# A change to a kernel

A Trainium2 kernel in raw Bass. Each change is traced through the code before it is run; then its result is given, and at the end why.

## The inputs

The reference program's inputs, by name, type and shape:

~~~text
x: float32 [3125, 64]
src: int32 [100000]
dst: int32 [100000]
edge_attr_32: float32 [100000, 32]
L1_gnn_We: float32 [32, 64]
L1_gnn_be: float32 [64]
L1_gnn_W1: float32 [64, 64]
L1_gnn_b1: float32 [64]
L1_gnn_gamma: float32 [64]
L1_gnn_beta: float32 [64]
L1_gnn_W2: float32 [64, 64]
L1_gnn_b2: float32 [64]
L2_gnn_W: float32 [64, 64]
L2_gnn_b: float32 [64]
L2_gnn_Wr: float32 [64, 64]
L2_gnn_br: float32 [64]
L3_gnn_W: float32 [64, 256]
L3_gnn_att_src: float32 [1, 4, 64]
L3_gnn_att_dst: float32 [1, 4, 64]
L3_gnn_bias: float32 [64]
~~~

## The kernel

This version passes the check below. Parts that the changes do not touch are left out, as marked.

~~~python
from contextlib import ExitStack
import concourse.bass as bass
from concourse import mybir
ALU = mybir.AluOpType
ACT = mybir.ActivationFunctionType
AX = mybir.AxisListType.X
F32 = mybir.dt.float32
F16 = mybir.dt.float16
BF16 = mybir.dt.bfloat16
I32 = mybir.dt.int32
P = 128
LO = 2048.0
# ... lines 13 to 15 left out
    def add(self, ins):
        ins.then_inc(self.sem, 1)
        self.n += 1
        return ins
    def here(self):
        self.eng.wait_ge(self.sem, self.base + self.n)
# ... lines 22 to 26 left out
def gnn_kernel(nc, x, dst, edges, We, be, W1, b1, gamma, beta, W2, b2, Wl, bl, Wr, br, Wg, att_s, att_d, bias_g, out):
    N, D = out.shape
# ... lines 29 to 43 left out
    H = att_s.shape[1]
# ... lines 45 to 50 left out
    XS = 256.0
    S1 = D + 1
# ... lines 53 to 59 left out
    NG = 5
    NT = T // NG
# ... lines 62 to 65 left out
    SEED = float(0x5F3759DF)
# ... lines 67 to 84 left out
    with ExitStack() as ctx:
# ... lines 86 to 160 left out
        F = sb("F", [P, T, 4 * S1], F16)
        FN = sb("FN", [P, T, 2 * S1], F16)
# ... lines 163 to 165 left out
        r1 = sb("r1", [P, NG, 2 * S1], F32)
# ... lines 167 to 173 left out
        rd = sb("rd", [P, NG], F32)
# ... lines 175 to 178 left out
        acc = xs
# ... lines 180 to 270 left out
        s_v3 = sem("s_v3")
# ... lines 272 to 310 left out
        def pairs_of(t0):
            return F[:, t0:t0 + NT, :].rearrange("p t (e l c) -> p (t e) l c", e=2, l=2)
        def unit(h, b, t):
            return (h * NG + b) * T + t
        TURN = {}
        for h_ in range(H):
            for b_ in range(NG):
                for j_ in range(NT):
                    TURN[h_, b_, j_] = (h_ * NG + b_) * NT + j_
        def before(h, b, j):
            mine = TURN[h, b, j]
            same = [n_ for (h_, b_, j_), n_ in TURN.items() if BANKS[b_][j_] == BANKS[b][j] and n_ < mine]
# ... lines 323 to 400 left out
        s_F = sem("s_F")
        s_post = sem("s_post")
        s_nad = sem("s_nad")
        s_M = sem("s_M")
        s_Mu = sem("s_Mu")
# ... lines 406 to 408 left out
        s_ring = sem("s_ring")
# ... lines 410 to 424 left out
        s_fhi = sem("s_fhi")
# ... lines 426 to 443 left out
        def _(sp):
# ... lines 445 to 465 left out
            for o_, i_ in ((w2[0:D, :], W2),
                           (w2[D:S1, :], b2[None, :]), (wlr[:, 0:D], Wl), (wlr[:, D:2 * D], Wr), (wg[0:D], Wg.rearrange("k (h d) -> k h d", h=H)),
                           (wg[D:P], Wg.rearrange("k (h d) -> k h d", h=H)),
                           (biases[:, 0], bl[None, :].to_broadcast([P, D])), (biases[:, 1], br[None, :].to_broadcast([P, D])),
                           (biases[:, 2], bias_g[None, :].to_broadcast([P, D]))):
# ... lines 471 to 479 left out
            for e, a_ in enumerate((att_s, att_d)):
                sp.dma_start(att[:, e], a_.to_broadcast([P, H, D])).then_inc(s_att, 16)
# ... lines 482 to 518 left out
            with sp.Else():
                sp.wait_ge(s_rowsout, 16)
                for blk in range(1, H * NG):
                    if blk >= 2:
                        sp.wait_ge(s_M, (blk - 1) * T)
                    else:
                        sp.wait_ge(s_whl, 1)
                    b_ = blk % NG
                    sp.dma_start(nadS[blk % 2], minus_dram[blk // NG:blk // NG + 1, b_ * NG * P:(b_ + 1) * NG * P].to_broadcast([P, NG * P])).then_inc(s_nadl[blk % 2], 16)
            for b in range(NG):
                t0 = b * NT
                sp.wait_ge(s_fin, b + 1)
                if b == NG - 1:
                    sp.dma_start(out[t0 * P:(t0 + FRONT) * P, :].rearrange("(t p) d -> p t d", p=P), acc[:, t0:t0 + FRONT, :]).then_inc(s_out, 16)
                    sp.wait_ge(s_end, 1)
                    sp.dma_start(out[(t0 + FRONT) * P:(T - 1) * P, :].rearrange("(t p) d -> p t d", p=P), acc[:, t0 + FRONT:T - 1, :]).then_inc(s_out, 16)
                    sp.wait_ge(s_end, 2)
                    sp.dma_start(out[(T - 1) * P:N, :], acc[0:LAST, T - 1, :]).then_inc(s_out, 16)
                else:
                    sp.dma_start(out[t0 * P:(t0 + NT) * P, :].rearrange("(t p) d -> p t d", p=P), acc[:, t0:t0 + NT, :]).then_inc(s_out, 16)
            sp.wait_ge(s_out, 16 * (NG + 2))
        @block.gpsimd
        def _(pool):
# ... lines 542 to 561 left out
            def side(kk, b):
# ... lines 563 to 565 left out
                pool.tensor_tensor(xc[:, b % 2, 0:n, :], xs[:, t0:t0 + n, :], nrm[:, 3, t0:t0 + n, None].to_broadcast([P, n, D]), ALU.mult).then_inc(s_xc, 1)
# ... lines 567 to 598 left out
            for b, (t0, n) in enumerate(BL):
# ... lines 600 to 606 left out
                pool.tensor_tensor(xc[:, b % 2, 0:n, :], xs[:, t0:t0 + n, :], biases[:, 0:1, :].to_broadcast([P, n, D]), ALU.add).then_inc(s_g, 1)
                pool.wait_ge(s_g, b + 2)
                pool.tensor_tensor(xc[:, b % 2, 0:n, :], xc[:, b % 2, 0:n, :], biases[:, 1:2, :].to_broadcast([P, n, D]), ALU.add).then_inc(s_xc, 1)
# ... lines 610 to 632 left out
        def _(act):
# ... lines 634 to 647 left out
            def positions(i, k):
                par = k % 2
                act.wait_ge(s_ki, i * 2 + (k + 1))
                act.activation(pl2[:, par], ki[:, 1, :, :, None].to_broadcast([P, WG, K, 2]), ACT.Copy).then_inc(s_pl, 1)
# ... lines 652 to 655 left out
            def low_attrs(i, k, u):
                w0, w1_ = HALVES[u]
                act.wait_ge(s_dif, i * 4 + (k * 2 + u + 1))
                act.activation(eahl[:, w0 * K:w1_ * K, DE:2 * DE], attrs(k % 2, w0, w1_), ACT.Copy, scale=LO).then_inc(s_lo, 1)
# ... lines 660 to 692 left out
            act.activation(w1[D:P, :], w1[D:P, :], ACT.Copy, scale=1.0 / LO).then_inc(s_wes, 1)
            act.activation(weS[DE:2 * DE, :], weS[DE:2 * DE, :], ACT.Copy, scale=1.0 / LO).then_inc(s_wes, 1)
# ... lines 695 to 701 left out
            def low(kk, b, extra=0):
                t0, n = BL[b]
                act.wait_ge(s_agg, kk * NB + (b + 1))
                if isinstance(kk, int) and kk >= 10:
                    if b >= 2 and kk == 12:
                        act.wait_ge(s_o, b - 1)
                    elif kk == 11 and b < 2:
# ... lines 709 to 713 left out
                act.activation(plo[:, b % 2, 0:n, :], bank[:, b, 0:n * 2 * D].rearrange("p (t c) -> p t c", c=2 * D)[:, :, D:2 * D], ACT.Copy, scale=1.0 / LO).then_inc(s_plo, 1)
# ... lines 715 to 747 left out
                act.activation(eaT[0:D, t0 * P:(t0 + n) * P], eaT[0:D, t0 * P:(t0 + n) * P], ACT.Relu, bias=bnv[:, 5:6], scale=bnv[:, 4:5]).then_inc(s_relu, 1)
            def root2(b):
                n = BL[b][1]
                act.wait_ge(s_var, NB + b + 1)
                act.activation(dev2(b)[:, 0:n], mv2(b)[:, 0:n, 1], ACT.Sqrt, bias=eps_c[:]).then_inc(s_sd, 1)
            def applied(b):
                t0, n = BL[b]
                act.wait_ge(s_rs, b + 1)
                for j in range(n):
                    last = act.activation(xs[:, t0 + j, :], sum2(b)[:, j, :], ACT.Identity, bias=shift2(b)[:, j:j + 1], scale=inv2(b)[:, j:j + 1])
                last.then_inc(s_ap, 1)
            for b in range(3):
                relu(b)
            root2(0)
            for b in range(NB):
                if b + 3 < NB:
                    relu(b + 3)
                if b + 1 < NB:
                    root2(b + 1)
                applied(b)
            for b in range(NB):
                low(11, b)
            def l2_take(b):
                n = BL[b][1]
                act.wait_ge(s_m7, b + 1)
                act.activation(zT[:, b % 2, 0:n * P], bank[:, 7, 0:n * P], ACT.Copy).then_inc(s_oT, 1)
            def high_x(b):
                t0, n = BL[b]
                act.wait_ge(s_x3, b + 1)
                act.activation(V[:, b % 2, 0:n, :], xs[:, t0:t0 + n, :], ACT.Copy, scale=LO).then_inc(s_xh, 1)
                act.activation(GH[:, 1, t0:t0 + n, 0:D], xs[:, t0:t0 + n, :], ACT.Copy).then_inc(s_xh, 1)
            def turned(b):
                t0, n = BL[b]
                act.wait_ge(s_xt, b + 1)
                act.activation(xT[:, t0 * P:(t0 + n) * P], bank[:, b, 0:n * P], ACT.Copy).then_inc(s_xT, 1)
            def high_f(h, g):
                gi = h * NG + g
                t0 = g * NT
                act.wait_ge(s_vx, gi + 1)
                if h:
                    act.wait_ge(s_Mu, unit(h - 1, NG - 1, t0 + NT - 1) + 1)
                act.activation(pairs_of(t0)[:, :, 0, :], Vx[gi % 2].rearrange("p t e c -> p (t e) c"), ACT.Copy, scale=1.0 / LO).then_inc(s_fhi, 1)
            def copy_nad():
                act.wait_ge(s_nad, 1)
                act.activation(nadS[0], pnad0, ACT.Copy).then_inc(s_nads, 1)
            for b in range(NB + 4):
                if b < NB:
                    low(12, b)
                if 1 <= b <= NB:
                    l2_take(b - 1)
                if 2 <= b < NB + 2:
                    root(2 * NB + b - 2, BL[b - 2][1])
                if 3 <= b < NB + 3:
                    high_x(b - 3)
                if b >= 4:
                    turned(b - 4)
                if b == 8:
                    copy_nad()
            act.activation(small[0:1, 61:62], onesP[0:1, :], ACT.Exp)
            act.wait_ge(s_arg, 1)
            act.activation(ex[:], ex[:], ACT.Exp, scale=1.0 / XS).then_inc(s_exp, 1)
            act.activation(small[0:1, 62:63], onesP[0:1, :], ACT.Sigmoid)
            high_f(0, 0)
            act.wait_ge(s_flag3, 1)
            dense3 = act.value_load(flag[0:1, 1:2], min_val=0, max_val=1)
            with act.If(dense3 == 1):
                def take(h, b):
                    act.wait_ge(s_Mu, unit(h, b, T - 1) + 1)
                    act.wait_ge(s_post, h * NG + b)
                    for j in range(NT):
                        t = b * NT + j
                        act.activation(r1[:, j], bank[:, BANKS[b][j], 0:2 * S1], ACT.Identity, scale=ex[:, 1, h, t:t + 1]).then_inc(s_c2, 1)
                for h in range(H):
                    for b in range(NG):
                        blk = h * NG + b
                        if blk:
                            act.wait_ge(s_nadl[blk % 2], 16 * ((blk + 1) // 2))
                        else:
                            act.wait_ge(s_nads, 1)
                        for t in range(T):
# ... lines 828 to 837 stand in the diff
                                if mi >= RB:
                                    act.wait_ge(s_Mu, mi - RB + 1)
                                    if unit_of(mi - RB) in APART:
                                        act.wait_ge(s_N, APART[unit_of(mi - RB)] + 1)
                                act.activation(Mr[:, mi % RB, :], nadS[blk % 2], ACT.Sigmoid, bias=steep[:, h, t:t + 1], scale=-STEEP / XS).then_inc(s_step, 1)
                act.activation(small[0:1, 63:64], onesP[0:1, :], ACT.Sqrt)
                act.wait_ge(s_post, H * NG - 1)
                for j in range(NT):
                    t = (NG - 1) * NT + j
                    act.wait_ge(s_Mu, unit(H - 1, NG - 1, T - LATE) + j + 1)
                    act.activation(r1[:, j], bank[:, BANKS[NG - 1][j], 0:2 * S1], ACT.Identity, scale=ex[:, 1, H - 1, t:t + 1]).then_inc(s_c2, 1)
                for part_, (a_, z_) in enumerate(((0, FRONT), (FRONT, NT))):
                    act.wait_ge(s_var, 3 * NB + part_ + 1)
                    act.activation(sd[:, a_:z_], mv[:, a_:z_, 1], ACT.Sqrt, bias=eps_c[:]).then_inc(s_sd, 1)
                act.wait_ge(s_rs, NB + 1)
                for j in range(FRONT):
                    t = (NG - 1) * NT + j
                    last = act.activation(acc[:, t, :], acc[:, t, :], ACT.Identity, bias=small[:, 40 + j:41 + j], scale=small[:, 32 + j:33 + j])
                last.then_inc(s_fin, 1)
            with act.Else():
                act.wait_ge(g_wa, 1)
                act.activation(g_ws[:, 2], g_ws[:, 1], ACT.Exp).then_inc(g_we, 1)
                with act.Fori(0, H) as h:
                    with act.Fori(0, GC) as ch:
                        act.wait_ge(g_wa, h * GC + (ch + 2))
                        act.activation(g_w[0:GE, 3 * H:4 * H], g_w[0:GE, 2 * H:3 * H], ACT.Exp).then_inc(g_we, 1)
                for b in range(NG):
                    root(3 * NB + b, NT)
        @block.vector
        def _(v):
            c = Count(v, s_v)
            c.add(v.memset(bound[:, 0:1], 0.0))
            c.add(v.memset(dsts[0:1, 0:ROW].bitcast(F32), 0.0))
            c.add(v.memset(jump[:, :, ROW:ROW + 1], float(ROW)))
            for k in range(8):
                c.here()
                c.add(v.tensor_scalar(bound[:, 2 ** k:2 ** (k + 1)], bound[:, 0:2 ** k], float(W * 2 ** k), None, ALU.add))
            c.here()
            v.sem_inc(s_bound, 1)
            v.wait_ge(s_wlo, 1)
            c.add(v.tensor_copy(wlo[:], bank[:, 2, 0:2]))
            c.here()
            v.tensor_scalar(ident, bound[:, 0:P], wlo[:, 0:1], None, ALU.is_equal).then_inc(s_ident, 1)
            v.wait_ge(s_first, 64)
            own_rows = dsts[:].rearrange("p (r c) -> p r c", c=ROW)
            c.add(v.tensor_copy(firsts[:], own_rows[:, 1:, 0]))
            v.tensor_tensor(jump[:, :, 0:ROW], own_rows[:, 1:], own_rows[:, 0:RC], ALU.subtract).then_inc(s_jump, 1)
            c.here()
            for k in range(RC):
                v.tensor_scalar(less[:, k], bound[0:RP], firsts[:, k:k + 1], None, ALU.is_gt).then_inc(s_less, 1)
            for b in range(2):
                v.wait_ge(s_rows, b + 1)
                v.tensor_copy(cnt[:, b:b + 1], bank[:, 6 + b, ROW:ROW + 1]).then_inc(s_cnt, 1)
                c.add(v.tensor_scalar(found[:], bank[:, 6 + b, 0:ROW], wlo[:, b:b + 1], None, ALU.is_lt, ALU.add, accum_out=cnt[:, 2 + b:3 + b]))
                c.here()
                v.sem_inc(s_cnt, 1)
                v.wait_ge(s_start, b + 1)
                v.tensor_scalar(starts_row[:, b * P:(b + 1) * P], bank[0:1, b, 0:P], -float(ROW), 0.0, ALU.add, ALU.max).then_inc(s_startrow, 1)
            v.wait_ge(s_iota, 7)
            def pairs(ap, n):
                return ap.rearrange("p (n e) -> p n e", e=2)[:, None, :, :].to_broadcast([P, n, ap.shape[1] // 2, 2])
            def along(one_hots, ramp, values):
                n = ramp.shape[1]
                v_ = values.rearrange("p w k -> p (w k)").rearrange("p (m e) -> p m e", e=2)[:, None, :, :].to_broadcast([P, n, NC // 2, 2])
                return v.tensor_tensor(one_hots.rearrange("p n (m e) -> p n m e", e=2), ramp[:, :, None, :].to_broadcast([P, n, NC // 2, 2]), v_, ALU.is_equal)
            def keys(i, k, step):
                par = k % 2
                edge = raw[:, par]
                c.here()
                if step == 0:
                    v.wait_ge(s_raw[par], i * (16 * WG) + 16 * WG * (k // 2 + 1))
                    if k:
                        v.wait_ge(s_pl, i * 2 + k)
                        v.wait_ge(s_ohj, i * 2 + k)
                    v.tensor_scalar(ki[:, 0], edge[:, :, :, 0], 7, None, ALU.arith_shift_right).then_inc(s_kt, 1)
                    c.add(v.tensor_tensor(dl16[:], edge[:, :, :, 1], woff[:], ALU.subtract))
                    v.tensor_scalar(ki[:, 1], edge[:, :, :, 0], 127, None, ALU.bitwise_and).then_inc(s_ki, 1)
                else:
                    v.wait_ge(s_kt, i * 2 + (k + 1))
                    c.add(v.scalar_tensor_tensor(key2[:, par], dl16[:, :, :, None].to_broadcast([P, WG, K, 2]), float(T), ki[:, 0, :, :, None].to_broadcast([P, WG, K, 2]), ALU.mult, ALU.add))
                    c.add(v.tensor_scalar(woff[:], woff[:], float(W * WG), None, ALU.add))
# ... lines 919 to 925 left out
            def build_unit(i, par, u):
# ... lines 927 to 930 left out
                for k in range(K):
                    half = WIDE[k] // 2
                    v.tensor_tensor(ohk[:, o:o + n, OK[k]:OK[k + 1]].rearrange("p w (n e) -> p w n e", e=2), pairs(iota_key[:, OK[k]:OK[k + 1]], n),
                                    key2[:, par, w0:w1_, k, None, :].to_broadcast([P, n, half, 2]), ALU.is_equal)
                v.tensor_tensor(ohp[:, o:o + n].rearrange("p w k (n e) -> p (w k) n e", e=2), pairs(iota_p[:], n * K),
                                pl2[:, par, w0:w1_].rearrange("p w k e -> p (w k) e")[:, :, None, :].to_broadcast([P, n * K, P // 2, 2]), ALU.is_equal).then_inc(s_oh, 1)
            def build_group(i, par, more):
                v.wait_ge(s_pl, i * 2 + (par + 1))
                c.here()
                for u in range(NU):
# ... lines 941 to 943 left out
                    elif more and u == 2:
# ... lines 945 to 947 left out
            for step in range(2):
                keys(0, 0, step)
# ... lines 950 to 958 left out
            def norms():
                c.add(v.reciprocal(nrm[:, 4:6, :], nrm[:, 0:2, :]))
                c.here()
                c.add(v.tensor_scalar(nrm[:, 7, :], nrm[:, 4, :], LO, None, ALU.mult))
            def more_norms():
# ... lines 964 to 966 left out
                c.add(v.tensor_scalar(nrm[:, 9, :], nd, LO, None, ALU.mult))
                c.here()
                c.add(v.tensor_scalar(nrm[:, 2, :], nrm[:, 6, :], 0.9 * LO, None, ALU.mult))
                c.add(v.tensor_tensor(nrm[:, 10, :], nrm[:, 9, :], nd, ALU.mult))
                c.add(v.tensor_scalar(nrm[:, 3, :], ns, 0.1 * LO, None, ALU.mult))
                c.here()
            def cols(row, t0, n):
                return nrm[:, row, t0:t0 + n, None].to_broadcast([P, n, D])
            def split(src, par, t0, n, shows=True):
                c.here()
                c.add(v.tensor_scalar(GH[:, par, t0:t0 + n, 0:D], src, 1.0 / LO, None, ALU.mult))
                c.here()
                last = v.scalar_tensor_tensor(GH[:, par, t0:t0 + n, D:2 * D], GH[:, par, t0:t0 + n, 0:D], -LO, src, ALU.mult, ALU.add)
# ... lines 980 to 983 left out
            def first(shows):
                for b, (t0, n) in enumerate(BL):
                    if not shows:
                        c.here()
                    elif b >= 2:
# ... lines 989 to 1009 left out
            c.add(v.tensor_scalar(chk1[:, 0:1], bank[0:1, 7, 256:257], float(E), None, ALU.is_equal))
            c.add(v.tensor_scalar(chk1[:, 1:2], bank[0:1, 7, 257:258], 0.0, None, ALU.is_equal))
            c.add(v.tensor_scalar(chk1[:, 3:4], bank[0:1, 7, 258:259], float(E), None, ALU.is_equal))
# ... lines 1013 to 1028 left out
            with v.If(dense == 0):
                v.wait_ge(g_cst, 5)
                with v.Fori(0, GC) as ch:
# ... lines 1032 to 1040 left out
                    v.tensor_scalar(g_ea[0:GE, DE:2 * DE], g_tmp[0:GE, :], LO, None, ALU.mult).then_inc(g_vA, 1)
# ... lines 1042 to 1096 left out
            def weights(step):
                if step == 0:
# ... lines 1099 to 1103 left out
                    c.add(v.memset(part[D:P, 0:1], 1.0 / LO))
# ... lines 1105 to 1111 left out
                elif step == 1:
                    c.add(v.tensor_scalar(w32[:, 0:H * D], wg.rearrange("p h d -> p (h d)"), XS, None, ALU.mult))
                    c.add(v.tensor_scalar(w32[:, H * D:GS + H], wa.rearrange("p e h -> p (e h)"), XS, None, ALU.mult))
# ... lines 1115 to 1121 left out
                elif step == 2:
                    c.here()
                    v.tensor_scalar(nad_w[:], whl[:, :, GS:GS + 1].to_broadcast([P, 2, P]), -1.0, None, ALU.mult).then_inc(s_whl, 1)
# ... lines 1125 to 1139 left out
            def norm(m, y, n, o):
# ... lines 1141 to 1151 left out
                c.add(v.reciprocal(small[:, 32:32 + n], sd[:, 0:n]))
# ... lines 1153 to 1158 left out
            for b, (t0, n) in enumerate(BL):
# ... lines 1160 to 1166 left out
                c.add(v.tensor_scalar(V[:, b % 2, 0:n, :], xb, LO, None, ALU.mult))
# ... lines 1168 to 1177 left out
            c.add(v.reciprocal(bnv[:, 3:4], bnv[:, 2:3]))
# ... lines 1179 to 1199 left out
            def l1_scales(b):
# ... lines 1201 to 1203 left out
                c.add(v.reciprocal(inv2(b)[:, 0:n], dev2(b)[:, 0:n]))
# ... lines 1205 to 1223 left out
                c.add(v.tensor_tensor(V[:, b % 2, 0:n, :], s_, cols(10, t0, n), ALU.mult))
                split(V[:, b % 2, 0:n, :], 0, t0, n)
            general_hop(12)
            def low_x(b):
                t0, n = BL[b]
                v.wait_ge(s_xh, 2 * b + 2)
                v.scalar_tensor_tensor(GH[:, 1, t0:t0 + n, D:2 * D], GH[:, 1, t0:t0 + n, 0:D], -LO, V[:, b % 2, 0:n, :], ALU.mult, ALU.add).then_inc(s_xl, 1)
            v.wait_ge(s_cst, 3)
            v.memset(own16, XS ** 0.5).then_inc(s_own, 1)
            for b in range(NB + 3):
                if b < NB:
                    t0, n = BL[b]
                    s_ = sums(12, b, False)
                    if b >= 2:
                        v.wait_ge(s_m7, b - 1)
                    v.tensor_tensor(z[:, b % 2, 0:n, 0:D], s_, cols(5, t0, n), ALU.mult).then_inc(s_o, 1)
                    own = bass.AP(C[:].tensor, C[:].offset + t0 * (TP + P), [list(C[:].ap[0]), [TP + P, n], [1, P]])
                    v.tensor_tensor(own, own, ident16[:, None, :].to_broadcast([P, n, P]), ALU.add).then_inc(s_self, 1)
                if 2 <= b < NB + 2:
                    t0, n = BL[b - 2]
                    v.wait_ge(s_y, NB + b - 1)
                    v.wait_ge(s_xc, 9 * NB + b - 1)
                    if b >= 4:
                        v.wait_ge(s_xl, b - 3)
                    v.tensor_tensor(V[:, b % 2, 0:n, :], bank[:, b - 2, 0:n * D].rearrange("p (t d) -> p t d", d=D), xc[:, b % 2, 0:n, :], ALU.add).then_inc(s_xcu, 1)
                    v.wait_ge(s_xcu, 9 * NB + b - 1 + 2)
                    norm(2 * NB + b - 2, V[:, b % 2, 0:n, :], n, xs[:, t0:t0 + n, :]).then_inc(s_x3, 1)
                if b >= 3:
                    low_x(b - 3)
            v.wait_ge(s_asad, 1)
            c.add(v.tensor_copy(asad[:].rearrange("p e h t -> p (e h) t"), pas.rearrange("p (t e) -> p e t", e=2 * H)))
            c.here()
            c.add(v.tensor_reduce(amax[:, 0, 0:H], asad[:, 0], AX, ALU.max))
            c.add(v.tensor_reduce(amax[:, 0, H:2 * H], asad[:, 0], AX, ALU.min))
            c.add(v.tensor_scalar(minus_d[:], asad[:, 1], -1.0, None, ALU.mult))
            c.here()
            v.tensor_scalar(amax[:, 0, H:2 * H], amax[:, 0, H:2 * H], -1.0, None, ALU.mult).then_inc(s_am, 1)
            c.add(v.tensor_scalar(steep[:], asad[:, 0], STEEP / XS, None, ALU.mult))
            v.wait_ge(s_A, 1)
            Ab = amax[:, 1, 0:H, None].to_broadcast([P, H, T])
            c.add(v.tensor_tensor(ex[:, 0], asad[:, 0], Ab, ALU.subtract))
            c.add(v.tensor_tensor(ex[:, 1], asad[:, 1], Ab, ALU.add))
            c.add(v.tensor_tensor(chk1[:, 0:H], amax[0:1, 1, 0:H], amax[0:1, 1, H:2 * H], ALU.add))
            c.here()
            c.add(v.tensor_scalar(ex[:, 2:4], ex[:, 0:2], 0.2, None, ALU.mult))
            c.add(v.tensor_reduce(chk1[:, 4:5], chk1[:, 0:H], AX, ALU.max))
            c.here()
            c.add(v.tensor_tensor(mx, ex[:, 1], ex[:, 3], ALU.max))
            c.add(v.tensor_scalar(chk1[:, 6:7], chk1[:, 4:5], WIDEST * XS, None, ALU.is_le))
            c.here()
            gd = ex[:].rearrange("p (a b) h t -> p a b (h t)", b=2)[:, :, 1]
            v.tensor_tensor(gd, gd, mx.rearrange("p h t -> p (h t)")[:, None, :].to_broadcast([P, 2, H * T]), ALU.subtract).then_inc(s_arg, 1)
            c.add(v.tensor_scalar(chk1[:, 7:8], wmax[:], 900.0, None, ALU.is_le))
            c.here()
            c.add(v.tensor_tensor(chk1[:, 5:6], chk1[:, 6:7], chk1[:, 7:8], ALU.mult))
            c.here()
            c.add(v.tensor_tensor(chk1[:, 4:5], chk1[:, 5:6], flag[:, 0:1], ALU.mult))
            c.here()
            v.tensor_copy(flag[:, 1:2], chk1[:, 4:5]).then_inc(s_flag3, 1)
            v.wait_ge(s_exp, 1)
            c.add(v.tensor_scalar(E2[:, 0], E2[:, 0], LO, None, ALU.mult))
            c.add(v.tensor_scalar(E2[:, 1], E2[:, 1], -LO, None, ALU.mult))
            c.here()
            def scaled(h, g):
                gi = h * NG + g
                t0 = g * NT
                v.wait_ge(s_xw, gi + 1)
                if gi >= 2:
                    v.wait_ge(s_F, gi - 1)
                v.tensor_tensor(Vx[gi % 2], pxw[:, :, None, :].to_broadcast([P, NT, 2, S1]),
                                E2[:, :, h, t0:t0 + NT].rearrange("p e t -> p t e")[:, :, :, None].to_broadcast([P, NT, 2, S1]), ALU.mult).then_inc(s_vx, 1)
            scaled(0, 0)
            v.wait_ge(s_nad, 2)
            v.tensor_copy(minus_row[:], bank[0:H * T, 1, 0:P]).then_inc(s_minusrow, 1)
            v.wait_ge(s_flag3, 1)
            dense3 = v.value_load(flag[0:1, 1:2], min_val=0, max_val=1)
            main, c = c, Count(v, s_v3)
            with v.If(dense3 == 1):
                def low_f(h, g):
                    gi = h * NG + g
# ... lines 1304 to 1328 stand in the diff
                        v.wait_ge(s_post, (H - 1) * NG + b + 1)
                        for j in range(NT):
                            c.add(v.bn_stats(small[:, 6 * j:6 * j + 6], acc[:, t0 + j, :]))
                    elif step == 1:
                        c.here()
                        for j in range(NT):
                            c.add(v.bn_aggr(mv[:, j, :], small[:, 6 * j:6 * j + 6]))
                        c.here()
                        c.add(v.tensor_scalar(nw[:, 0], mv[:, :, 1], EPS, None, ALU.add))
                        c.here()
                        c.add(v.tensor_scalar(nw[:, 1].bitcast(I32), nw[:, 0].bitcast(I32), 1, None, ALU.arith_shift_right))
                        c.here()
                        c.add(v.tensor_scalar(nw[:, 2].bitcast(I32), nw[:, 1].bitcast(I32), -1.0, SEED, ALU.mult, ALU.add))
                    elif step < 5:
                        c.here()
                        c.add(v.tensor_tensor(nw[:, 3], nw[:, 2], nw[:, 2], ALU.mult))
                        c.here()
                        c.add(v.scalar_tensor_tensor(nw[:, 1], nw[:, 3], -0.5, nw[:, 0], ALU.mult, ALU.mult))
                        c.here()
                        c.add(v.scalar_tensor_tensor(nw[:, 2], nw[:, 1], 1.5, nw[:, 2], ALU.add, ALU.mult))
                    else:
                        c.here()
                        for j in range(NT):
                            last = v.tensor_scalar(acc[:, t0 + j, :], acc[:, t0 + j, :], mv[:, j, 0:1], nw[:, 2, j:j + 1], ALU.subtract, ALU.mult)
                            if j < NT - 1:
                                c.add(last)
                        last.then_inc(s_fin, 1)
                def complement(h, b, t):
                    ni = APART[h, b, t]
                    v.wait_ge(s_M, unit(h, b, t) + 1)
                    if ni >= RN:
# ... lines 1360 to 1365 stand in the diff
                    for b in range(NG):
                        blk = h * NG + b
                        for t in range(T):
# ... lines 1369 to 1386 stand in the diff
                                if t == 14:
# ... lines 1388 to 1397 stand in the diff
                            else:
                                if blk:
                                    v.wait_ge(s_nadl[blk % 2], 16 * ((blk + 1) // 2))
                                else:
                                    v.wait_ge(s_nads, 1)
                                if mi >= RB:
                                    v.wait_ge(s_Mu, mi - RB + 1)
                                    if unit_of(mi - RB) in APART:
                                        v.wait_ge(s_N, APART[unit_of(mi - RB)] + 1)
                                v.scalar_tensor_tensor(Mr[:, mi % RB, :], nadS[blk % 2], asad[:, 0, h, t:t + 1], C[:, t, b * NT * P:(b + 1) * NT * P], ALU.is_lt, ALU.mult).then_inc(s_M, 1)
                            if t and apart(h, b, t - 1):
                                complement(h, b, t - 1)
                def tile_in(j):
                    t = (NG - 1) * NT + j
                    v.wait_ge(s_c2, TURN[H - 1, NG - 1, j] + 1)
                    v.scalar_tensor_tensor(r1[:, j], bank[:, BANKS[NG - 1][j], 2 * S1:4 * S1], ex[:, 3, H - 1, t:t + 1], r1[:, j], ALU.mult, ALU.add).then_inc(s_ring, 1)
                def joined(a_, z_):
                    v.wait_ge(s_ring, TURN[H - 1, NG - 1, z_ - 1] + 1)
                    c.add(v.scalar_tensor_tensor(q[:, a_:z_], r1[:, a_:z_, S1:2 * S1], 1.0 / LO, r1[:, a_:z_, 0:S1], ALU.mult, ALU.add))
                    c.here()
                    c.add(v.tensor_scalar(rd[:, a_:z_], q[:, a_:z_, D], 1e-16 * XS, float(H), ALU.add, ALU.mult))
                def shares(a_, z_):
                    c.here()
                    c.add(v.reciprocal(rd[:, a_:z_], rd[:, a_:z_]))
                def added(a_, z_):
                    c.here()
                    for j in range(a_, z_):
                        t = (NG - 1) * NT + j
                        c.add(v.scalar_tensor_tensor(acc[:, t, :], q[:, j, 0:D], rd[:, j:j + 1], acc[:, t, :], ALU.mult, ALU.add))
                def moments(a_, z_):
                    c.here()
                    for j in range(a_, z_):
                        c.add(v.bn_stats(small[:, 6 * j:6 * j + 6], acc[:, (NG - 1) * NT + j, :]))
                    c.here()
                    for j in range(a_, z_):
                        last = v.bn_aggr(mv[:, j, :], small[:, 6 * j:6 * j + 6])
                        if j < z_ - 1:
                            c.add(last)
                    last.then_inc(s_var, 1)
                def inverse(a_, z_, m):
                    v.wait_ge(s_var, m)
                    v.wait_ge(s_sd, m)
                    c.add(v.reciprocal(small[:, 32 + a_:32 + z_], sd[:, a_:z_]))
                    c.here()
                for j in range(FRONT):
                    tile_in(j)
                joined(0, FRONT)
                tile_in(FRONT)
                shares(0, FRONT)
                added(0, FRONT)
                for j in range(FRONT + 1, NT):
                    tile_in(j)
                moments(0, FRONT)
                joined(FRONT, NT)
                shares(FRONT, NT)
                inverse(0, FRONT, 3 * NB + 1)
                v.scalar_tensor_tensor(small[:, 40:40 + FRONT], mv[:, 0:FRONT, 0], -1.0, small[:, 32:32 + FRONT], ALU.mult, ALU.mult).then_inc(s_rs, 1)
                added(FRONT, NT)
                moments(FRONT, NT)
                inverse(FRONT, NT, 3 * NB + 2)
                for j in range(FRONT, NT):
                    t = (NG - 1) * NT + j
                    v.tensor_scalar(acc[:, t, :], acc[:, t, :], mv[:, j, 0:1], small[:, 32 + j:33 + j], ALU.subtract, ALU.mult).then_inc(s_end, 1)
            with v.Else():
                v.wait_ge(g_cst3, 5)
                v.wait_ge(s_nads, 1)
                v.wait_ge(s_fhi, 1)
                x_ = Count(v, g_vX)
                for t in range(T):
                    v.wait_ge(g_xt, t + 1)
                    v.tensor_copy(eaT[0:D, t * P:(t + 1) * P], bank[0:D, 2 + t % 2, 0:P]).then_inc(g_xtc, 1)
                    v.wait_ge(g_xw, t + 1)
                    x_.add(v.tensor_copy(asad[:].rearrange("p e h t -> p (e h) t")[:, :, t], bank[:, t % 2, H * D:GS + H]))
                    v.tensor_copy(g_tabs[:, t, 0:H * D], bank[:, t % 2, 0:H * D]).then_inc(g_xwt, 1)
                x_.here()
                x_.add(v.tensor_copy(g_nm, asad[:, 0].rearrange("p h t -> p t h")))
                x_.add(v.tensor_copy(g_tabd[:, :, H:2 * H], asad[:, 1].rearrange("p h t -> p t h")))
                v.wait_ge(g_xwt, T)
                v.tensor_copy(g_tabs[:, :, H * D:GS], asad[:, 0].rearrange("p h t -> p t h")).then_inc(g_tabs_r, 1)
                x_.here()
                with v.Fori(0, GC) as ch:
# ... lines 1479 to 1485 left out
                    with v.Fori(0, T) as t:
# ... lines 1487 to 1489 left out
                        v.tensor_tensor(g_val, g_R, g_pen[:, None, :].to_broadcast([P, H, GE]), ALU.add).then_inc(g_vM, 1)
# ... lines 1491 to 1506 left out
                y_.add(v.tensor_tensor(acc[:], acc[:], biases[:, 2:3, :].to_broadcast([P, T, D]), ALU.add))
# ... lines 1508 to 1511 left out
                with v.Fori(0, H) as h:
# ... lines 1513 to 1536 left out
                    v.tensor_tensor(g_t2, g_tabs[:, :, bass.ds(h * D, D)], w_.to_broadcast([P, T, D]), ALU.mult).then_inc(g_acc, 1)
# ... lines 1538 to 1541 left out
                    v.tensor_scalar(g_num[:, :, D:S1], g_num[:, :, D:S1], 1e-16, float(H), ALU.add, ALU.mult).then_inc(g_acc, 1)
                    v.wait_ge(g_acc, k_ + 8)
                    v.reciprocal(g_t2[:, :, 0:1], g_num[:, :, D:S1]).then_inc(g_acc, 1)
                    v.wait_ge(g_acc, k_ + 9)
                    v.tensor_tensor(g_num[:, :, 0:D], g_num[:, :, 0:D], g_t2[:, :, 0:1].to_broadcast([P, T, D]), ALU.mult).then_inc(g_acc, 1)
                    v.wait_ge(g_acc, k_ + 10)
                    v.tensor_tensor(acc[:], acc[:], g_num[:, :, 0:D], ALU.add).then_inc(g_acc, 1)
                    v.wait_ge(g_acc, k_ + 11)
                c = Count(v, g_vF)
                for b in range(NG):
                    norm(3 * NB + b, acc[:, b * NT:(b + 1) * NT, :], NT, acc[:, b * NT:(b + 1) * NT, :]).then_inc(*((s_fin, 1) if b < NG - 1 else (s_end, 2)))
# ... lines 1553 to 1555 left out
        def _(pe):
# ... lines 1557 to 1879 left out
            with pe.If(dense3 == 1):
                def plain(k, t_, t, start):
                    pe.matmul(bank[:, k, 2 * S1:4 * S1], C[:, t, t_ * P:(t_ + 1) * P], FN[:, t, :], start=start, stop=False)
                def masked(k, mi, j, t, a_, z_, start):
                    return pe.matmul(bank[:, k, a_:z_], Mr[:, mi % RB, j * P:(j + 1) * P], F[:, t, a_:z_], start=start, stop=t == T - 1)
                xw(0, 1)
                pe.wait_ge(s_self, NB)
                for h in range(H):
                    for b in range(NG):
                        t0 = b * NT
                        blk = h * NG + b
                        ahead = T if b else EARLY if h else 0
                        lead = 2 if blk else 0
                        if b == 0 and h:
                            pe.wait_ge(s_F, blk + 3)
                        if blk == 1:
                            pe.wait_ge(s_minusrow, 1)
                        for j in range(lead):
                            if before(h, b, j):
                                pe.wait_ge(s_ring, before(h, b, j))
# ... lines 1900 to 1911 left out
                        for t in range(T - LATE if last_block else T):
                            mi = unit(h, b, t)
                            if b == 0 and t >= ahead and t % NT == 0:
                                pe.wait_ge(s_F, blk + t // NT + 1)
                            if blk == 0 and t in (2, 6, 10):
                                xw(0, 2 + t // 4)
                            elif blk and b == 0 and t in (1, 8):
                                xw(h, 3 + t // 8)
                            elif h < H - 1 and b == NG - 2 and t in (2, 10):
                                xw(h + 1, t // 10)
                            elif h < H - 1 and b == NG - 1 and t == 1:
                                xw(h + 1, 2)
                            if t == 0:
                                for j in range(lead, NT):
                                    if before(h, b, j):
                                        pe.wait_ge(s_ring, before(h, b, j))
                            elif not apart(h, b, t):
# ... lines 1929 to 1931 left out
                            for j in range(1 if t in sooner(h, b) else 0, NT):
# ... lines 1933 to 1935 left out
                                elif t == 0 and j < lead:
                                    masked(k, mi, j, t, 0, 2 * S1, False)
                                    last = masked(k, mi, j, t, 2 * S1, 4 * S1, False)
                                elif t == 0:
# ... lines 1940 to 1944 left out
                            if t and apart(h, b, t - 1):
                                ni = APART[h, b, t - 1]
                                pe.wait_ge(s_N, ni + 1)
                                for j in range(NT):
                                    last = pe.matmul(bank[:, BANKS[b][j], 2 * S1:4 * S1], Nr[ni % RN][:, j * P:(j + 1) * P], F[:, t - 1, 2 * S1:4 * S1], start=False, stop=False)
# ... lines 1950 to 1959 left out
            with pe.Else():
# ... lines 1961 to 1973 left out
                with pe.Fori(0, GC) as ch:
                    pe.wait_ge(g_gaths, ch * 16 + 16)
                    pe.wait_ge(g_R_r, ch + 1)
                    for h in range(H):
                        pe.matmul(bank[:, 0, h * GE:(h + 1) * GE], g_rs[0:GE, H * D + h:H * D + h + 1].to_broadcast([GE, P]), ident[0:GE, 0:GE], start=h == 0, stop=h == H - 1)
                    pe.matmul(bank[:, 1, 0:GE], g_sd[0:GE, 1:2].to_broadcast([GE, P]), ident[0:GE, 0:GE], start=True, stop=True).then_inc(g_Rp, 1)
# ... lines 1980 to 2007 left out
    after = _np.zeros((512, packed["edges"].shape[1]), packed["edges"].dtype)
# ... lines 2009 to 2021 left out
~~~

## The check

Each version is built for the chip and then run in the instruction-level simulator with its race detector on. The run must end, and the outputs must be finite and agree with the reference within bounds. A version can fail by a data race, a semaphore race, a deadlock, NaN or inf, wrong values, a read of memory that it has not written, or a refusal by the build. The simulator fills memory that was never written with NaN and refuses most reads of bytes that still belong to an earlier tile.

## Change 1, to the kernel above

~~~diff
--- before.py
+++ after.py
@@ -828,10 +828,10 @@
                             mi = unit(h, b, t)
                             if t == 4 and blk:
                                 take((blk - 1) // NG, (blk - 1) % NG)
-                            if blk == 0 and t in (1, 6, 11, 16):
+                            if blk == 0 and t in (1, 8, 13, 18):
                                 high_f(0, (t + 4) // 5)
-                            if blk and b == 0 and t in (9, 16):
-                                high_f(h, 3 + t // 16)
+                            if blk and b == 0 and t in (11, 18):
+                                high_f(h, 3 + t // 18)
                             if b == NG - 1 and h < H - 1 and t in (11, 16, 21):
                                 high_f(h + 1, (t - 11) // 5)
                             if by_act(h, b, t):
@@ -1304,25 +1304,32 @@
                     t0 = g * NT
                     v.wait_ge(s_fhi, gi + 1)
                     c.add(v.scalar_tensor_tensor(pairs_of(t0)[:, :, 1, :], pairs_of(t0)[:, :, 0, :], -LO, Vx[gi % 2].rearrange("p t e c -> p (t e) c"), ALU.mult, ALU.add))
+                def plain_f(g):
+                    t0 = g * NT
                     c.here()
-                    v.tensor_scalar(FN[:, t0:t0 + NT, :], F[:, t0:t0 + NT, 2 * S1:4 * S1], -1.0, None, ALU.mult).then_inc(s_F, 1)
+                    v.tensor_scalar(FN[:, t0:t0 + NT, :].rearrange("p t (l c) -> p l t c", l=2), F[:, t0:t0 + NT, 2 * S1:4 * S1].rearrange("p t (l c) -> p l t c", l=2), -1.0, None, ALU.mult).then_inc(s_F, 1)
                 def evicted(h, b):
                     for j in range(NT):
                         t = b * NT + j
                         v.wait_ge(s_c2, TURN[h, b, j] + 1)
                         v.scalar_tensor_tensor(r1[:, j], bank[:, BANKS[b][j], 2 * S1:4 * S1], ex[:, 3, h, t:t + 1], r1[:, j], ALU.mult, ALU.add).then_inc(s_ring, 1)
-                def post(h, b):
+                def post(h, b, step):
                     t0 = b * NT
-                    v.wait_ge(s_ring, TURN[h, b, NT - 1] + 1)
-                    c.add(v.scalar_tensor_tensor(q, r1[:, :, S1:2 * S1], 1.0 / LO, r1[:, :, 0:S1], ALU.mult, ALU.add))
-                    c.here()
-                    c.add(v.tensor_scalar(rd[:], q[:, :, D], 1e-16 * XS, float(H), ALU.add, ALU.mult))
-                    c.here()
-                    c.add(v.reciprocal(rd[:], rd[:]))
-                    c.here()
-                    c.add(v.tensor_tensor(q[:, :, 0:D], q[:, :, 0:D], rd[:, :, None].to_broadcast([P, NT, D]), ALU.mult))
-                    c.here()
-                    v.tensor_tensor(acc[:, t0:t0 + NT, :], acc[:, t0:t0 + NT, :], q[:, :, 0:D], ALU.add).then_inc(s_post, 1)
+                    if step == 0:
+                        v.wait_ge(s_ring, TURN[h, b, NT - 1] + 1)
+                        c.add(v.scalar_tensor_tensor(q, r1[:, :, S1:2 * S1], 1.0 / LO, r1[:, :, 0:S1], ALU.mult, ALU.add))
+                    elif step == 1:
+                        c.here()
+                        c.add(v.tensor_scalar(rd[:], q[:, :, D], 1e-16 * XS, float(H), ALU.add, ALU.mult))
+                    elif step == 2:
+                        c.here()
+                        c.add(v.reciprocal(rd[:], rd[:]))
+                    elif step == 3:
+                        c.here()
+                        c.add(v.tensor_tensor(q[:, :, 0:D], q[:, :, 0:D], rd[:, :, None].to_broadcast([P, NT, D]), ALU.mult))
+                    else:
+                        c.here()
+                        v.tensor_tensor(acc[:, t0:t0 + NT, :], acc[:, t0:t0 + NT, :], q[:, :, 0:D], ALU.add).then_inc(s_post, 1)
                 def final(b, step):
                     t0 = b * NT
                     if step == 0:
@@ -1360,6 +1367,7 @@
                         v.wait_ge(s_Nu, ni - RN + 1)
                     v.tensor_tensor(Nr[ni % RN], Mr[:, unit(h, b, t) % RB, :], C[:, t, b * NT * P:(b + 1) * NT * P], ALU.subtract).then_inc(s_N, 1)
                 low_f(0, 0)
+                plain_f(0)
                 scaled(0, 1)
                 v.wait_ge(s_self, NB)
                 for h in range(H):
@@ -1369,18 +1377,22 @@
                             mi = unit(h, b, t)
                             if t == 4 and blk:
                                 evicted((blk - 1) // NG, (blk - 1) % NG)
-                            if t == 5 and blk:
-                                post((blk - 1) // NG, (blk - 1) % NG)
+                            if 5 <= t < 10 and blk:
+                                post((blk - 1) // NG, (blk - 1) % NG, t - 5)
                             if blk == 0:
                                 if t in (5, 10, 15):
                                     scaled(0, (t + 5) // 5)
-                                elif t in (2, 7, 12, 17):
-                                    low_f(0, (t + 3) // 5)
+                                elif t in (2, 8, 13, 18):
+                                    low_f(0, (t + 2) // 5)
+                                elif t in (3, 9, 14, 19):
+                                    plain_f((t + 1) // 5)
                             elif b == 0:
                                 if t in (8, 15):
                                     scaled(h, 2 + t // 7)
-                                elif t in (11, 18):
+                                elif t in (12, 18):
                                     low_f(h, 2 + t // 9)
+                                elif t in (13, 19):
+                                    plain_f(2 + t // 9)
                             if b == NG - 2 and h < H - 1 and t in (10, 15):
                                 scaled(h + 1, (t - 10) // 5)
                             if b == NG - 1 and h < H - 1:
@@ -1388,10 +1400,12 @@
                                     scaled(h + 1, 2)
                                 elif t in (12, 17, 22):
                                     low_f(h + 1, (t - 12) // 5)
+                                elif t in (13, 18, 23):
+                                    plain_f((t - 13) // 5)
                             if h == 0 and b == 0 and t == 14:
                                 c.add(v.tensor_tensor(acc[:], acc[:], biases[:, 2:3, :].to_broadcast([P, T, D]), ALU.add))
-                            if h == H - 1 and b >= 1 and t in (8, 10, 12, 14, 16, 18):
-                                final(b - 1, (t - 8) // 2)
+                            if h == H - 1 and b >= 1 and t in (10, 12, 14, 16, 18, 20):
+                                final(b - 1, (t - 10) // 2)
                             if by_act(h, b, t):
                                 v.wait_ge(s_step, steps(h, b, t))
                                 v.tensor_tensor(Mr[:, mi % RB, :], Mr[:, mi % RB, :], C[:, t, b * NT * P:(b + 1) * NT * P], ALU.mult).then_inc(s_M, 1)
~~~

### Trace

1. The hunks, in order.
 - ACT, blk 0: `high_f(0, (t + 4) // 5)` moves to t = 1, 8, 13, 18. Later heads: t = 11, 18. These touch F, Vx, `s_fhi`.
 - Vector: `low_f` is split. The FN write and its `s_F` increment move into `plain_f(g)`, with a `p l t c` view.
 - Vector: `post` is cut into five steps (q, rd, acc, `s_post`).
 - Vector: `plain_f(0)` follows `low_f(0, 0)`.
 - Vector loop: `post` steps at t = 5..9; `low_f` and `plain_f` at new t for blk 0 and for b == 0, and `plain_f` at new t for the last block of a head.
 - Vector: `final` steps at t = 10..20.

2. ACT's indices. For t = 1, 8, 13, 18, `(t + 4) // 5` gives 5//5 = 1, 12//5 = 2, 17//5 = 3, 22//5 = 4. For t = 11, 18, `3 + t // 18` gives 3, 4. Groups keep their order, so `s_fhi` still means gi + 1. `high_f` waits `s_vx` for gi + 1. Group 2 needs `scaled(0, 2)`, issued by Vector at t = 5, and ACT asks at t = 8. Each group stays served once on this side.

3. The new operand of `plain_f`. F columns 2*S1 to 4*S1 and FN's 2*S1 columns split as l = 2, c = S1, then transposed to p, l, t, c. Both sides are [P, 2, 5, S1] fp16 in SBUF, with one partition dim plus three free dims. Element (l, t, c) maps to the same column on both sides. F is written as `(e l c)`, so e = 1 is exactly columns 2*S1 to 4*S1. The value is right and dim 0 still steps partitions. The Trainium skill requires fp16 operands to start at a multiple of 2 bytes, which these do.

4. Does the split lose the wait between F's low half and FN? `low_f` counts its write through `c.add`. `plain_f` begins with `c.here()`, which waits for every counted Vector operation so far. The read of F follows the completed write, and `s_F` rises only on FN's completion. Closed for the group that `plain_f` is actually given.

5. `post` by steps. Step 0 waits `s_ring` and writes q; steps 1 to 4 each begin with `c.here()`. Could something overwrite q, rd or r1 between t = 5 and t = 9? The printed inserts are `scaled`, `low_f`, `plain_f`, `complement` and the mask products, none of which write q or rd. ACT's `take` rewrites r1 only at t == 4 of the next block, after `s_post` reaches h * NG + b. The last step at t = 9 gives `s_post` before that. Closed.

6. `final(b - 1, ...)` at t = 10, 12, ..., 20 gives steps 0 to 5. Step 0 waits `s_post` at (H-1)*NG + b, the count given by the same block's t = 9 step. Vector issued it earlier, so no cycle arises. The last step's `s_fin` lands at t = 20.

7. Later-head indices. b == 0: `low_f(h, 2 + t // 9)` at 12, 18 gives 3, 4; `plain_f(2 + t // 9)` at 13, 19 gives 3, 4. Last block of a head: `low_f` at 12, 17, 22 gives 0, 1, 2; `plain_f((t - 13) // 5)` at 13, 18, 23 gives 0, 1, 2. All pair up.

8. blk 0 indices. `low_f(0, (t + 2) // 5)` at 2, 8, 13, 18 gives 4//5 = 0, 10//5 = 2, 15//5 = 3, 20//5 = 4. `plain_f((t + 1) // 5)` at 3, 9, 14, 19 gives 4//5 = 0, 10//5 = 2, 15//5 = 3, 20//5 = 4. Group 1 is absent from both lists, where the old `(t + 3) // 5` at t = 2 gave 1. So `low_f(0, 0)` and `plain_f(0)` are issued a second time, and F's low half for t = 5..9 and FN[:, 5:10] are not written in head 0.

9. What does the repeat at t = 2 do? It waits `s_fhi` >= 1, already met. It writes `pairs_of(0)[:, :, 1, :]`, the low halves of F[:, 0:5], from the high halves and `Vx[0]`. Vx[0] still holds group 0, since `scaled(0, 2)` comes at t = 5. The values are therefore the same, but the bytes are rewritten. Then t = 3 rewrites FN[:, 0:5].

10. Is PE kept off those bytes? PE in block 0 waits `s_F` >= 1 at t = 0, satisfied by the first `plain_f(0)`. It then uses F[:, 0, ...] in `masked` for unit 0, once its mask is ready; the masks of units 0 and 1 are issued by Vector before its t = 2 writes. For Vector to rewrite F[:, 0:5] safely it would have to wait for PE's reads. Its repeated `low_f` waits only `s_fhi`. The `s_Mu` waits apply only for `mi >= RB`, and RB's value is not printed; even RB = 1 would order only the units it names. `complement` waits `s_Nu` only for `ni >= RN`. `scaled` is not called in that interval. No printed line orders the rewrite after PE's reads of F at units 0 and 1, nor the FN rewrite at t = 3 after the `plain` matmuls. The Trainium skill's big-picture page states that engines run in parallel and meet only through semaphores, so this pair is unordered even though equal values are written.

11. Does the count hang? `plain_f` is still called five times in head 0, so `s_F` reaches 5. `scaled`'s wait of gi - 1 and PE's of blk + t // NT + 1 are met. No deadlock; PE instead passes `s_F` >= 2 at t = 5 on the false increment.

12. What PE then reads. `masked` for t = 5..9 takes F columns S1 to 2*S1 and 3*S1 to 4*S1, and `plain` takes FN[:, 5:10]. No printed write gives these before that point, so PE would read bytes of F and FN that are not written in head 0. This is a second consequence, later in the run than the t = 2 and t = 3 rewrites. Whether these buffers overlay older data is in lines left out.

13. Weighing. One slip in the blk 0 indices yields both an unordered rewrite of F and FN group 0 under PE's reads, and group 1 left unwritten. The rewrite is met first, several units before group 1 is used, and no printed wait orders it. The forecast is a data race reported by the detector, with the unwritten read or NaN as the next possibility.

Verdict before the run: it fails with a data race (chance of passing: 3 in 100).

### Result

The version failed with a data race.

~~~text
RaceCondition: Single-core race (core 0)
WRITE(F) without proper synchronization with prior op READ(F) which is PE instruction #10646, but this WRITE is only synchronized with PE instructions through #10637.
Prior Instruction I-18787 :  PE Matmult out=[dt.float32@bank_set+2560:[[4096, 128], [1, 260]]] in=[dt.float16@F_set:[[6500, 128], [1, 260]], dt.float16@Mr_set+512:[[3840, 128], [1, 128]]] start_tensor_calc=True stop_tensor_calc=False tile_size=(128, 128) tile_position=(0, 0)  update:S[s_Mu]++1
Current Instruction I-6153 : DVE TensorScalarPtr wait:S[s_fhi]>=1 out=[dt.float16@F_set+65:[[6500, 128], [130, 10], [1, 65]]] in=[dt.float16@F_set:[[6500, 128], [130, 10], [1, 65]], -2048, dt.float32@eaT_set+1600:[[3200, 128], [1, 650]]] op0=AluOpType.mult reverse0=False op1=AluOpType.add reverse1=False apply_transpose=False is_tensor_scalar_addr=False is_scalar_tensor_tensor=True is_tensor_tensor_scan=False negate_second_output=False  update:S[s_v3]++1
~~~

## Trying a fix

Steps 8 to 10 found this. The message's DVE write waits `s_fhi` >= 1 and starts at F+65 over 10 pairs: the repeated `low_f(0, 0)` at t = 2. PE #10646 still reads F there; the write is ordered only through #10637. Both blk 0 index expressions must give 1, 2, 3, 4.

~~~diff
--- before.py
+++ after.py
@@ -1384,7 +1384,7 @@
                                     scaled(0, (t + 5) // 5)
                                 elif t in (2, 8, 13, 18):
-                                    low_f(0, (t + 2) // 5)
+                                    low_f(0, (t + 4) // 5)
                                 elif t in (3, 9, 14, 19):
-                                    plain_f((t + 1) // 5)
+                                    plain_f((t + 3) // 5)
                             elif b == 0:
                                 if t in (8, 15):
~~~

At t = 2, 8, 13, 18 and at t = 3, 9, 14, 19 the patched indices give 1, 2, 3, 4, so group 0 is written once and group 1 exists before PE uses it. `s_fhi`, `s_vx` and `s_F` keep their counts, and each group is ready before PE's waits at t = 5, 10, 15, 20. The remaining risk is a second fault in the moved `post` or `final` steps, or against a left-out line; that seems small. Chance of passing: 90 in 100.

The patched version passed the check.

The patched version passed, so the run bears out the cause and the forecast; it was not run on a chip. The patch cures the fault: both index formulas now name groups 1, 2, 3, 4 at the new positions. It adds no wait and gives up none of the change's split or moved steps. The two edited lines were tested only together, so neither is proven alone.

## Why change 1 failed

A write needs an ordering after another engine's read of the same bytes even when it stores equal values. That rule comes from the race message; the Trainium skill's big-picture page says that engines meet only through semaphores. Before the change, `(t + 3) // 5` at t = 2, 7, 12, 17 gave groups 1 to 4, which kept F[:, 0:5] and FN[:, 0:5] from a second write in block 0.

A chip would be harmed too (not run). The rewrite carries equal values, but group 1 is never prepared for head 0, while the repeated `plain_f(0)` supplies the second `s_F` increment that lets PE read it.

The trace in hindsight. The forecast of the trace was right. Steps 8 to 10 decided it: the index list 0, 2, 3, 4, the wait on `s_fhi` >= 1 only, and PE's earlier read of group 0 of F.

Step 10 left RB open; the message settles it, since Mr's row of 3840 over 640 per slot is six slots, so no `s_Mu` wait applies at t = 2 in block 0. The FN rewrite at t = 3 and the unprepared group 1 of step 12 were not reached by the failing run, and the patched version has neither. Step 12 left open whether older data lies under those buffers; the results do not settle that.

To carry over. When unrolled work is moved to new loop positions, recompute every index formula at every new position and check that each group occurs exactly once, counting the calls made before the loop. A repeated producer call can race with readers already released and also signal for a group that nobody wrote.
